# A change to a kernel

A Trainium2 kernel in raw Bass. Each change is traced through the code before it is run; then its result is given, and at the end why.

## The inputs

The reference program's inputs, by name, type and shape:

~~~text
x: float32 [3125, 64]
src: int32 [103125]
dst: int32 [103125]
edge_attr_64: float32 [103125, 64]
L0_gnn_enc_node_w: float32 [64, 64]
L0_gnn_enc_node_b: float32 [64]
L0_gnn_enc_edge_w: float32 [64, 64]
L0_gnn_enc_edge_b: float32 [64]
L0_gnn_ln_g: float32 [4, 64]
L0_gnn_ln_b: float32 [4, 64]
L0_gnn_mlp1_w: float32 [4, 64, 128]
L0_gnn_mlp1_b: float32 [4, 128]
L0_gnn_mlp_ln_g: float32 [4, 128]
L0_gnn_mlp_ln_b: float32 [4, 128]
L0_gnn_mlp2_w: float32 [4, 128, 64]
L0_gnn_mlp2_b: float32 [4, 64]
L0_gnn_t: float32 [4]
~~~

## The kernel

This version passes the check below. Parts that the changes do not touch are left out, as marked.

~~~python
import concourse.bass as bass
from concourse import mybir
from contextlib import ExitStack
P = 128
F = 64
HID = 128
LAYERS = 4
NODES = 3125
EDGES = 103125
NT = -(-NODES // P)
NP_ROWS = NT * P
HALVES = 2
CH = 1024
KT = CH // P
BANK = 512
SLOTS = 3
XS = 2
PB = 4
EA = -(-EDGES // HALVES)
EB = EDGES - EA
COLS = -(-EA // BANK) * BANK
NCH = -(-COLS // CH)
ROWS = P // HALVES
RC = COLS // ROWS
SKIP = (COLS - EA) // P
CHUNK_ROWS = P * HALVES * KT
BOUNDARY_ROW = NCH * CHUNK_ROWS
ZERO_ROW = BOUNDARY_ROW + 1
TABLE_ROWS = BOUNDARY_ROW + 2
EPS_MSG = 1e-7
LN_EPS = 1e-5
BIG = 1.5e38
FAR = 1 << 20
GROUPS = [(0, 4), (4, 4), (8, 4), (12, 4), (16, 4), (20, 3), (23, 2)]
NG = len(GROUPS)
TG = 4
H0_GROUPS = [(0, 7), (7, 7), (14, 7), (21, 4)]
KEEP_PIECES = [(0, 4), (4, 20), (20, 64)]
KEY_SLOTS = 3
assert ROWS * RC == COLS and sum(n for _, n in GROUPS) == NT and sum(n for _, n in H0_GROUPS) == NT
def width(c):
    return min(CH, COLS - c * CH)
def tiles(c):
    return width(c) // P
def pieces(c):
    return 2 * (width(c) // BANK)
def first_tile(c):
    return SKIP if c == 0 else 0
PIECES_BEFORE = [0]
for _c in range(NCH):
    PIECES_BEFORE.append(PIECES_BEFORE[-1] + pieces(_c))
GATHERS_BEFORE = [[0] for _ in range(SLOTS)]
for _c in range(NCH):
    GATHERS_BEFORE[_c % SLOTS].append(GATHERS_BEFORE[_c % SLOTS][-1] + HALVES * (tiles(_c) - first_tile(_c)))
assert NCH % SLOTS == 0
def gnn_kernel(nc, x_nodes, x_t, dst_stream, src_tiles, attr_t, enc_node_w, enc_node_b, enc_edge_w, enc_edge_b,
               ln_g, ln_b, mlp1, mlp_ln_g, mlp_ln_b, mlp2_w, mlp2_b, t_in,
               z_table, rows_table, keep_dram, keys_dram, out):
    f32, i32, u8 = mybir.dt.float32, mybir.dt.int32, mybir.dt.uint8
    ALU, ACT, AX = mybir.AluOpType, mybir.ActivationFunctionType, mybir.AxisListType
    dst_now = [dst_stream[h, 1:1 + COLS].rearrange("(r c) -> r c", c=RC) for h in range(HALVES)]
    dst_before = [dst_stream[h, 0:COLS].rearrange("(r c) -> r c", c=RC) for h in range(HALVES)]
    z_rows = z_table.rearrange("(t p) f -> p t f", p=P)
    rows_by_chunk = rows_table[0:BOUNDARY_ROW, :].rearrange("(c p h k) e -> c p h (k e)", c=NCH, p=P, h=HALVES)
    with ExitStack() as ctx:
        def sb(name, shape, dt=f32):
            return ctx.enter_context(nc.sbuf_tensor(name, shape, dt))
        def slots(name, n, shape, dt=f32):
            return [sb(f"{name}{s}", shape, dt) for s in range(n)]
        def sem(name):
            return ctx.enter_context(nc.semaphore(name))
        def sems(name, n):
            return [sem(f"{name}{s}") for s in range(n)]
        ident = sb("ident", [P, P])
# ... lines 75 to 98 left out
        carry = slots("carry", SLOTS, [P, 2])
        state_all = sb("state_all", [P, 2, 2, CH])
        state = [state_all[:, s] for s in range(2)]
        rows_all = sb("rows_all", [P, 2, HALVES, KT, 2, F])
        rows = [rows_all[:, s] for s in range(2)]
        below = state_all[:, :, :, :].rearrange("p a b c -> p (a b c)")[:, 0:NT * P].rearrange("p (t r) -> p t r", r=P)
        xT = rows_all[:, :, :, :, :, :].rearrange("p s h k q f -> p (s h k q f)")[0:F + 1, 0:NP_ROWS]
        ends = sb("ends", [1, 3 * P])
        ends_max = sb("ends_max", [1, F])
        ends_shift = sb("ends_shift", [1, P])
        ends_exp = sb("ends_exp", [1, P])
        ends_w = sb("ends_w", [1, 2, P])
        ends_row = sb("ends_row", [1, 2, F])
        zero_row = sb("zero_row", [1, 2 * F])
        x_sb = sb("x_sb", [P, NT, F])
        z_sb = sb("z_sb", [P, NT, F])
        h_sb = sb("h_sb", [P, NT, F])
        agg = sb("agg", [P, NT, 2 * F])
        na = slots("na", 2, [P, TG, F])
        nb = slots("nb", 2, [P, TG, F])
# ... lines 119 to 127 left out
        var1, sd1, rstd1 = (slots(n, 2, [P, TG]) for n in ("var1", "sd1", "rstd1"))
        var2, sd2, rstd2 = (slots(n, 2, [P, TG]) for n in ("var2", "sd2", "rstd2"))
        var3, sd3, rstd3, mean3 = (slots(n, 2, [P, TG]) for n in ("var3", "sd3", "rstd3", "mean3"))
        agg_flat = agg[:, :, :].rearrange("p t e -> p (t e)")
        keys = agg_flat[:, 0:RC]
        key_rows = [agg_flat[:, (1 + i) % KEY_SLOTS * RC:((1 + i) % KEY_SLOTS + 1) * RC] for i in range(KEY_SLOTS)]
        dnow = msg[0][:, 0:RC].bitcast(i32)
# ... lines 135 to 144 left out
        at_end = sb("at_end", [P, NT])
# ... lines 146 to 151 left out
        cnt_eq = sb("cnt_eq", [P, NT])
        in_b = sb("in_b", [P, NT])
        pos_f = sb("pos_f", [P, NT])
        col_i = sb("col_i", [P, NT], i32)
        chunk_i = sb("chunk_i", [P, NT], i32)
        tile_i = sb("tile_i", [P, NT], i32)
        lane_i = sb("lane_i", [P, NT], i32)
        chunk_f = sb("chunk_f", [P, NT])
        tile_f = sb("tile_f", [P, NT])
        lane_f = sb("lane_f", [P, NT])
        pos_i = sb("pos_i", [P, NT], i32)
        X = [ctx.enter_context(nc.psum_tensor(f"X{s}", [P, CH], f32)) for s in range(XS)]
        pt = [ctx.enter_context(nc.psum_tensor(f"pt{s}", [P, BANK], f32)) for s in range(PB)]
        in_bank = [X[0][:, s * BANK:(s + 1) * BANK] for s in range(2)]
        hid_bank = [X[1][:, s * BANK:(s + 1) * BANK] for s in range(2)]
        turn_bank = [pt[0], pt[1]]
        conv_bank = [pt[2], pt[3]]
        h0_bank = [in_bank[0], in_bank[1], hid_bank[0], hid_bank[1]]
        settled = sem("settled")
        x_landed, dst_landed, consts_landed, consts_set = sem("x_landed"), sem("dst_landed"), sem("consts_landed"), sem("consts_set")
        params_landed, t_landed, idx_landed, nodes_landed = sem("params_landed"), sem("t_landed"), sem("idx_landed"), sem("nodes_landed")
        pool_set, ident_set, zero_stored = sem("pool_set"), sem("ident_set"), sem("zero_stored")
# ... lines 174 to 180 left out
        attr_landed, gathered, stored = sems("attr_landed", SLOTS), sems("gathered", SLOTS), sems("stored", 2)
        x_ready, msg_ready, tm_ready, pen_ready = sem("x_ready"), sem("msg_ready"), sem("tm_ready"), sem("pen_ready")
        run_max, seg_max, seg_copied, shifted = sem("run_max"), sem("seg_max"), sem("seg_copied"), sem("shifted")
        exp_ready, dropped, drop_exp, carry_ready = sem("exp_ready"), sem("dropped"), sem("drop_exp"), sem("carry_ready")
        weighted, den_ready, num_ready = sem("weighted"), sem("den_ready"), sem("num_ready")
        turned, rows_ready = sem("turned"), sem("rows_ready")
        ends_t, ends_shifted, ends_exped, ends_step = sem("ends_t"), sem("ends_shifted"), sem("ends_exped"), sem("ends_step")
        ends_ready, ends_stored = sem("ends_ready"), sem("ends_stored")
        agg_gathered = sems("agg_gathered", NG)
# ... lines 190 to 197 left out
        N_X, N_DST, N_CONST, N_PARAM = 3, 6, 3, 7
        PREP_CHUNKS = range(1, 1 + NT)
        @block.sync
        def _(sp):
# ... lines 202 to 213 left out
            def load_attr(g):
                if g >= SLOTS:
                    sp.wait_ge(x_ready, g - SLOTS + 1)
                c = g % NCH
                sp.dma_start(attr[g % SLOTS][:, 0:width(c)], attr_t[c * P:(c + 1) * P, 0:width(c)])\
                    .then_inc(attr_landed[g % SLOTS], 16)
# ... lines 220 to 245 left out
            sp.wait_ge(consts_set, 4)
            sp.dma_start(rows_table[ZERO_ROW:ZERO_ROW + 1, :], zero_row[:, :]).then_inc(zero_stored, 16)
            loaded = 3
            for layer in range(LAYERS):
                for c in range(NCH):
                    g = layer * NCH + c
                    while loaded <= min(g + SLOTS + 2, (layer + 1) * NCH + SLOTS - 1, LAYERS * NCH - 1):
                        load_attr(loaded)
                        loaded += 1
                    sp.wait_ge(rows_ready, layer * PIECES_BEFORE[NCH] + PIECES_BEFORE[c + 1])
                    if tiles(c) == KT or layer == 0:
                        sp.dma_start(rows_by_chunk[c], rows[g % 2].rearrange("p h k q f -> p h (k q f)"))\
                            .then_inc(stored[g % 2], 16)
                    else:
                        sp.dma_start(rows_by_chunk[c][:, :, 0:tiles(c) * 2 * F],
                                     rows[g % 2][:, :, 0:tiles(c)].rearrange("p h k q f -> p h (k q f)"))\
                            .then_inc(stored[g % 2], 16)
                    if c == NCH - 1:
                        sp.wait_ge(ends_ready, layer + 1)
                        sp.dma_start(rows_table[BOUNDARY_ROW:BOUNDARY_ROW + 1, :],
                                     ends_row[:, :, :].rearrange("o q f -> o (q f)")).then_inc(ends_stored, 16)
                if layer < LAYERS - 1:
                    for i, (t, n) in enumerate(GROUPS):
                        sp.wait_ge(z_ready, layer * NG + i + 1)
# ... lines 270 to 280 left out
        def _(pool):
            nc.gpsimd.memset(ident[:, :], 0.0).then_inc(ident_set, 1)
            pool.wait_ge(ident_set, 1)
            nc.gpsimd.affine_select(out=ident[:, :], in_=ident[:, :], compare_op=ALU.not_equal, fill=1.0, base=0,
                                    pattern=[[-1, P]], channel_multiplier=1).then_inc(ident_set, 1)
# ... lines 286 to 289 left out
            def settle():
                pool.sem_inc(settled, 1)
            def gather_keys(i):
                if i == 0:
                    pool.wait_ge(rows_found, 1)
                    pool.wait_ge(keys_stored, 16)
                if i >= KEY_SLOTS:
                    pool.wait_ge(keys_counted, i - KEY_SLOTS + 1)
                settle()
                pool.indirect_dma_start(out=key_rows[i % KEY_SLOTS], out_offset=None, in_=keys_dram,
                                        in_offset=bass.IndirectOffsetOnAxis(ap=row_i[:, i:i + 1], axis=0))\
                    .then_inc(keys_gathered[i % KEY_SLOTS], 16)
            for layer in range(LAYERS):
                if layer == 0:
                    pool.wait_ge(idx_landed, 16)
                    pool.wait_ge(z_stored, 16 * len(H0_GROUPS))
                else:
                    pool.wait_ge(z_stored, 16 * (len(H0_GROUPS) + layer * NG))
                for c in range(NCH):
                    g = layer * NCH + c
                    s = g % SLOTS
                    if g >= SLOTS:
                        pool.wait_ge(x_ready, g - SLOTS + 1)
                    settle()
                    for n in range(first_tile(c) * HALVES, tiles(c) * HALVES):
# ... lines 315 to 317 left out
                            .then_inc(gathered[s], 16)
                    if layer == 0 and c in PREP_CHUNKS:
                        gather_keys(c - PREP_CHUNKS[0])
                pool.wait_ge(stored[0], 16 * ((layer + 1) * NCH // 2 + ((layer + 1) * NCH) % 2))
                pool.wait_ge(stored[1], 16 * ((layer + 1) * NCH // 2))
                pool.wait_ge(ends_stored, 16 * (layer + 1))
                if layer == 0:
                    pool.wait_ge(zero_stored, 16)
                    pool.wait_ge(pos_ready, 1)
                settle()
                for i, (t0, n) in enumerate(GROUPS):
# ... lines 329 to 333 left out
        def _(pe):
            pe.wait_ge(x_landed, 16 * N_X)
            pe.wait_ge(consts_set, 3)
            for i, (t0, n) in enumerate(H0_GROUPS):
                for t in range(t0, t0 + n):
# ... lines 339 to 343 left out
            pe.wait_ge(consts_landed, 16 * N_CONST)
            pe.wait_ge(pool_set, 2)
            pe.wait_ge(h0_copied, len(H0_GROUPS))
            def edge_sum(layer, c):
                g = layer * NCH + c
                s = g % SLOTS
                pe.wait_ge(attr_landed[s], 16 * (g // SLOTS + 1))
                x = X[g % XS]
                if g >= XS:
                    pe.wait_ge(num_ready, g - XS + 1)
                for b in range(0, width(c), BANK):
                    nc.tensor.matmul(x[:, b:b + BANK], enc_edge2[:, :], attr[s][:, b:b + BANK], start=True, stop=False)
                pe.wait_ge(gathered[s], 16 * (layer * GATHERS_BEFORE[s][-1] + GATHERS_BEFORE[s][c // SLOTS + 1]))
                for k in range(tiles(c)):
                    last = nc.tensor.matmul(x[:, k * P:(k + 1) * P], gath[s][:, k * P:(k + 1) * P], ident[:, :],
                                            is_transpose=True, start=False, stop=((k + 1) * P % BANK == 0))
                last.then_inc(x_ready, 1)
            def turn_states(layer, c):
                g = layer * NCH + c
                done = layer * PIECES_BEFORE[NCH] + PIECES_BEFORE[c]
                for q in range(2):
                    if q == 0:
                        pe.wait_ge(den_ready, g + 1)
                    else:
                        pe.wait_ge(num_ready, g + 1)
                    for b in range(0, width(c), BANK):
                        bank = pt[done % PB]
                        if done >= PB:
                            pe.wait_ge(rows_ready, done - PB + 1)
                        for k in range(BANK // P):
                            last = nc.tensor.transpose(bank[:, k * P:(k + 1) * P],
                                                       state[g % 2][:, q, b + k * P:b + (k + 1) * P], ident[:, :])
                        last.then_inc(turned, 1)
                        done += 1
            def turn_in(q, i, n):
                pe.wait_ge(in_ready, q + 1)
                for k in range(n):
                    last = nc.tensor.transpose(in_bank[q % 2][0:F, k * P:(k + 1) * P], node_in[q % 2][:, k, :], ident[:, :])
                last.then_inc(in_t, 1)
            def hidden(q, i, n, layer):
                pe.wait_ge(in_copied, q + 1)
                for k in range(n):
                    last = nc.tensor.matmul(hid_bank[q % 2][:, k * HID:(k + 1) * HID], inT[q % 2][:, k * P:(k + 1) * P],
                                            w1[:, layer, :], start=True, stop=True)
                last.then_inc(hidden_ready, 1)
            def turn_hid(q, i, n):
                pe.wait_ge(hid_ready, q + 1)
                for k in range(n):
                    last = nc.tensor.transpose(turn_bank[q % 2][:, k * P:(k + 1) * P], hid[q % 2][:, k, :], ident[:, :])
                last.then_inc(hid_t, 1)
            def convolve(q, i, n, layer):
                pe.wait_ge(hid_copied, q + 1)
                for k in range(n):
                    last = nc.tensor.matmul(conv_bank[q % 2][:, k * F:(k + 1) * F], hidT[q % 2][:, k * P:(k + 1) * P],
                                            w2[:, layer, :], start=True, stop=True)
                last.then_inc(conv_ready, 1)
            for layer in range(LAYERS):
                if layer > 0:
                    pe.wait_ge(h_added, layer * NG)
                edge_sum(layer, 0)
                for c in range(1, NCH):
                    edge_sum(layer, c)
                    turn_states(layer, c - 1)
                turn_states(layer, NCH - 1)
                g = layer * NCH + NCH - 1
                w = width(NCH - 1)
                last_col = [seg[g % SLOTS][:, 1:2], state[g % 2][:, 0, w - 1:w], state[g % 2][:, 1, w - 1:w]]
                for n, col in enumerate(last_col):
                    last = nc.tensor.matmul(in_bank[1][0:1, n * P:(n + 1) * P], col, ident[:, :], start=True, stop=True)
                last.then_inc(ends_t, 1)
                if layer == 0:
                    pe.wait_ge(weights_ready, 1)
                for i in range(NG + 1):
                    q = layer * NG + i
# ... lines 418 to 426 left out
        def _(act):
            def penalties(layer, c):
                g = layer * NCH + c
                s = g % SLOTS
                w = width(c)
                if layer == 0:
                    for i, (a, b) in enumerate(KEEP_PIECES):
                        if a * RC <= c * CH + w:
                            act.wait_ge(keep_landed[i], 16 * HALVES)
                if g >= SLOTS:
                    act.wait_ge(seg_max, g - SLOTS + 1)
                nc.scalar.activation(pen[s][:, 0:w + 1], keep8[:, c * CH:c * CH + w + 1], ACT.Copy,
                                     scale=BIG, bias=-BIG).then_inc(pen_ready, 1)
            def messages(layer, c):
                g = layer * NCH + c
                s = g % SLOTS
                w = width(c)
                act.wait_ge(x_ready, g + 1)
                if g >= SLOTS:
                    act.wait_ge(weighted, g - SLOTS + 1)
                nc.scalar.activation(msg[s][:, 0:w], X[g % XS][:, 0:w], ACT.Relu, bias=edge_bias[:, :]).then_inc(msg_ready, 1)
                act.wait_ge(msg_ready, g + 1)
                nc.scalar.activation(X[g % XS][:, 0:w], msg[s][:, 0:w], ACT.Copy, scale=tcol[:, layer:layer + 1])\
                    .then_inc(tm_ready, 1)
            def exponents(layer, c):
                g = layer * NCH + c
                s = g % SLOTS
                w = width(c)
                before = width((c - 1) % NCH)
                act.wait_ge(seg_copied, g + 1)
                nc.scalar.activation(drop[s][:, 0:1], seg[(g - 1) % SLOTS][:, 1:2], ACT.Relu, bias=seg[s][:, 0:1], scale=-1.0)\
                    .then_inc(dropped, 1)
                act.wait_ge(dropped, g + 1)
                nc.scalar.activation(drop[s][:, 1:2], drop[s][:, 0:1], ACT.Exp, scale=-1.0).then_inc(drop_exp, 1)
                act.wait_ge(drop_exp, g + 1)
                if g > 0:
                    act.wait_ge(num_ready, g)
                nc.scalar.activation(carry[s][:, :], state[(g - 1) % 2][:, :, before - 1], ACT.Copy, scale=drop[s][:, 1:2])\
                    .then_inc(carry_ready, 1)
                act.wait_ge(shifted, g + 1)
                nc.scalar.activation(X[g % XS][:, 0:w], X[g % XS][:, 0:w], ACT.Exp).then_inc(exp_ready, 1)
            def copy_rows(layer, c):
                g = layer * NCH + c
                done = layer * PIECES_BEFORE[NCH] + PIECES_BEFORE[c]
                k = BANK // P
                if g >= 2:
                    act.wait_ge(stored[g % 2], 16 * (g // 2))
                for part in range(2):
                    for b in range(width(c) // BANK):
                        act.wait_ge(turned, done + 1)
                        nc.scalar.activation(rows[g % 2][:, :, b * k:(b + 1) * k, part, :].rearrange("p h k f -> p k h f"),
                                             pt[done % PB][:, :].rearrange("p (k h f) -> p k h f", k=k, h=HALVES),
                                             ACT.Copy).then_inc(rows_ready, 1)
                        done += 1
            def denominators(layer, i):
                t, n = GROUPS[i]
                act.wait_ge(agg_gathered[i], 16 * n * (layer + 1))
                nc.scalar.activation(nb[(layer * NG + i) % 2][:, 0:n, :], agg[:, t:t + n, 0:F], ACT.Copy, bias=1e-16)\
                    .then_inc(nb_ready, 1)
            def copy_in(q, n):
                act.wait_ge(in_t, q + 1)
                nc.scalar.activation(inT[q % 2][0:F, 0:n * P], in_bank[q % 2][0:F, 0:n * P], ACT.Copy).then_inc(in_copied, 1)
            def square_hidden(q, n):
                act.wait_ge(hidden_ready, q + 1)
                nc.scalar.activation(sq1[q % 2][:, 0:n, :], hid_bank[q % 2][:, 0:n * HID].rearrange("p (k e) -> p k e", k=n),
                                     ACT.Square).then_inc(hidden_sq, 1)
            def deviation(count, ready, var, sd, n, scale, done):
                act.wait_ge(ready, count)
                nc.scalar.activation(sd[:, 0:n], var[:, 0:n], ACT.Sqrt, bias=eps_col[:, :], scale=scale).then_inc(done, 1)
            def copy_hid(q, n, layer):
                act.wait_ge(hid_t, q + 1)
                nc.scalar.activation(hidT[q % 2][:, 0:n * P], turn_bank[q % 2][:, 0:n * P], ACT.Relu,
                                     bias=b1c[:, layer:layer + 1], scale=g1c[:, layer:layer + 1]).then_inc(hid_copied, 1)
            def square_h(q, t, n):
                act.wait_ge(h_added, q + 1)
                nc.scalar.activation(sq2[q % 2][:, 0:n, :], h_sb[:, t:t + n, :], ACT.Square).then_inc(h_sq, 1)
            def write_z(q, t, n):
                act.wait_ge(zn_ready, q + 1)
                nc.scalar.activation(z_sb[:, t:t + n, :], zn[q % 2][:, 0:n, :], ACT.Relu).then_inc(z_ready, 1)
            def square_y(i, n):
                act.wait_ge(y_ready, i + 1)
                nc.scalar.activation(sq3[i % 2][:, 0:n, :], yn[i % 2][:, 0:n, :], ACT.Square).then_inc(y_sq, 1)
            for i, (t, n) in enumerate(H0_GROUPS):
                act.wait_ge(h0_ready, i + 1)
                nc.scalar.activation(z_sb[:, t:t + n, :], h0_bank[i][:, 0:n * F].rearrange("p (t f) -> p t f", f=F), ACT.Copy)\
                    .then_inc(h0_copied, 1)
            act.wait_ge(consts_landed, 16 * N_CONST)
            act.wait_ge(consts_set, 5)
            for layer in range(LAYERS):
                for c in range(NCH):
                    if c == 0:
                        penalties(layer, 0)
                        if layer == 0:
                            act.wait_ge(t_landed, 16)
                    messages(layer, c)
                    if c >= 2:
                        copy_rows(layer, c - 2)
                    exponents(layer, c)
                    if c < NCH - 1:
                        penalties(layer, c + 1)
                copy_rows(layer, NCH - 2)
                copy_rows(layer, NCH - 1)
                act.wait_ge(ends_shifted, layer + 1)
                nc.scalar.activation(ends_exp[:, :], ends_shift[:, :], ACT.Exp).then_inc(ends_exped, 1)
                if layer == 0:
                    act.wait_ge(params_landed, 16 * N_PARAM)
                denominators(layer, 0)
                for i in range(NG + 3):
# ... lines 535 to 556 left out
        def _(dve):
            v = nc.vector
            class Steps:
                def __init__(self, s):
                    self.s, self.n = s, 0
                def mark(self, ins):
                    self.n += 1
                    ins.then_inc(self.s, 1)
                def wait(self):
                    dve.wait_ge(self.s, self.n)
                def link(self, ins):
                    self.mark(ins)
                    self.wait()
# ... lines 570 to 605 left out
            p.link(v.tensor_scalar(row_f[:, :], row_f[:, :], float(ROWS - 1), None, ALU.add))
            v.tensor_copy(row_i[:, :], row_f[:, :]).then_inc(rows_found, 1)
            p.link(v.memset(state[1][:, :, width(NCH - 1) - 1:width(NCH - 1)], 0.0))
            def softmax_sums(layer, c):
                g = layer * NCH + c
                s = g % SLOTS
                w = width(c)
                x = X[g % XS][:, 0:w]
                dve.wait_ge(tm_ready, g + 1)
                dve.wait_ge(pen_ready, g + 1)
                if g > 0:
                    dve.wait_ge(seg_copied, g)
                v.tensor_tensor_scan(out=x, data0=pen[s][:, 0:w], data1=x, initial=seg[(g - 1) % SLOTS][:, 1:2],
                                     op0=ALU.add, op1=ALU.max).then_inc(run_max, 1)
                dve.wait_ge(run_max, g + 1)
                v.tensor_tensor_scan(out=x[:, ::-1], data0=pen[s][:, 1:w + 1][:, ::-1], data1=x[:, ::-1],
                                     initial=-BIG, op0=ALU.add, op1=ALU.max).then_inc(seg_max, 1)
                dve.wait_ge(seg_max, g + 1)
                v.tensor_copy(seg[s][:, :], X[g % XS][:, 0:w:w - 1]).then_inc(seg_copied, 1)
                dve.wait_ge(seg_copied, g + 1)
                v.scalar_tensor_tensor(out=x, in0=msg[s][:, 0:w], scalar=tcol[:, layer:layer + 1], in1=x,
                                       op0=ALU.mult, op1=ALU.subtract).then_inc(shifted, 1)
                keep = keep8[:, c * CH:c * CH + w]
                dve.wait_ge(exp_ready, g + 1)
                dve.wait_ge(carry_ready, g + 1)
                if g >= 2:
                    dve.wait_ge(turned, layer * PIECES_BEFORE[NCH] + PIECES_BEFORE[c - 1] if c >= 1 else
                                layer * PIECES_BEFORE[NCH] - pieces(NCH - 1))
                v.tensor_tensor_scan(out=state[g % 2][:, 0, 0:w], data0=keep, data1=x, initial=carry[s][:, 0:1],
                                     op0=ALU.mult, op1=ALU.add).then_inc(den_ready, 1)
                dve.wait_ge(den_ready, g + 1)
                v.tensor_tensor(x, x, msg[s][:, 0:w], ALU.mult).then_inc(weighted, 1)
                dve.wait_ge(weighted, g + 1)
                v.tensor_tensor_scan(out=state[g % 2][:, 1, 0:w], data0=keep, data1=x, initial=carry[s][:, 1:2],
                                     op0=ALU.mult, op1=ALU.add).then_inc(num_ready, 1)
            def count_keys(i):
                dve.wait_ge(keys_gathered[i % KEY_SLOTS], 16 * (i // KEY_SLOTS + 1))
# ... lines 643 to 649 left out
            def find_positions():
# ... lines 651 to 655 left out
                p.link(v.tensor_tensor(pos_f[:, :], pos_f[:, :], cnt_le[:, :], ALU.add))
                p.link(v.scalar_tensor_tensor(out=pos_f[:, :], in0=in_b[:, :], scalar=float(-COLS), in1=pos_f[:, :],
                                              op0=ALU.mult, op1=ALU.add))
                p.link(v.tensor_copy(col_i[:, :], pos_f[:, :]))
                p.mark(v.tensor_single_scalar(chunk_i[:, :], col_i[:, :], CH.bit_length() - 1, ALU.arith_shift_right))
                p.mark(v.tensor_single_scalar(tile_i[:, :], col_i[:, :], CH - P, ALU.bitwise_and))
                p.link(v.tensor_single_scalar(lane_i[:, :], col_i[:, :], P - 1, ALU.bitwise_and))
                p.mark(v.tensor_copy(chunk_f[:, :], chunk_i[:, :]))
                p.mark(v.tensor_copy(tile_f[:, :], tile_i[:, :]))
                p.link(v.tensor_copy(lane_f[:, :], lane_i[:, :]))
                p.mark(v.tensor_scalar(tile_f[:, :], tile_f[:, :], 1.0 / P, None, ALU.mult))
                p.link(v.tensor_scalar(pos_f[:, :], chunk_f[:, :], float(CHUNK_ROWS), None, ALU.mult))
                p.link(v.scalar_tensor_tensor(out=pos_f[:, :], in0=lane_f[:, :], scalar=float(HALVES * KT), in1=pos_f[:, :],
                                              op0=ALU.mult, op1=ALU.add))
                p.link(v.scalar_tensor_tensor(out=pos_f[:, :], in0=in_b[:, :], scalar=float(KT), in1=pos_f[:, :],
                                              op0=ALU.mult, op1=ALU.add))
                p.link(v.tensor_tensor(pos_f[:, :], pos_f[:, :], tile_f[:, :], ALU.add))
                p.link(v.tensor_scalar(lane_f[:, :], pos_f[:, :], -1.0, float(BOUNDARY_ROW), ALU.mult, ALU.add))
                p.link(v.tensor_tensor(lane_f[:, :], lane_f[:, :], at_end[:, :], ALU.mult))
                p.link(v.tensor_tensor(pos_f[:, :], pos_f[:, :], lane_f[:, :], ALU.add))
                p.link(v.tensor_scalar(pos_f[:, :], pos_f[:, :], float(-ZERO_ROW), None, ALU.add))
                p.link(v.tensor_tensor(pos_f[:, :], pos_f[:, :], cnt_eq[:, :], ALU.mult))
                p.link(v.tensor_scalar(pos_f[:, :], pos_f[:, :], float(ZERO_ROW), None, ALU.add))
                v.tensor_copy(pos_i[:, :], pos_f[:, :]).then_inc(pos_ready, 1)
            def centre_weights():
                dve.wait_ge(params_landed, 16 * N_PARAM)
# ... lines 682 to 697 left out
            def merge_ends(layer):
                e = ns
                dve.wait_ge(ends_t, layer + 1)
                e.link(v.tensor_copy(ends[:, :], in_bank[1][0:1, 0:3 * P]))
                e.link(v.tensor_scalar(ends[:, F:P], ends[:, F:P], pen_same[0:1, :], None, ALU.add))
                e.link(v.tensor_tensor(ends_max[:, :], ends[:, 0:F], ends[:, F:P], ALU.max))
                e.mark(v.tensor_tensor(ends_shift[:, 0:F], ends[:, 0:F], ends_max[:, :], ALU.subtract))
                v.tensor_tensor(ends_shift[:, F:P], ends[:, F:P], ends_max[:, :], ALU.subtract).then_inc(ends_shifted, 1)
                dve.wait_ge(ends_exped, layer + 1)
                e.mark(v.tensor_tensor(ends_w[:, 0, :], ends[:, P:2 * P], ends_exp[:, :], ALU.mult))
                e.link(v.tensor_tensor(ends_w[:, 1, :], ends[:, 2 * P:3 * P], ends_exp[:, :], ALU.mult))
                v.tensor_tensor(ends_row[:, :, :], ends_w[:, :, 0:F], ends_w[:, :, F:P], ALU.add).then_inc(ends_ready, 1)
            def numerators(layer, i):
                t, n = GROUPS[i]
                s = (layer * NG + i) % 2
                dve.wait_ge(agg_gathered[i], 16 * n * (layer + 1))
                ns.mark(v.scalar_tensor_tensor(out=na[s][:, 0:n, :], in0=agg[:, t:t + n, 0:F], scalar=EPS_MSG,
                                               in1=agg[:, t:t + n, F:2 * F], op0=ALU.mult, op1=ALU.add))
            def root(count, ready, sd, rstd, n):
                dve.wait_ge(ready, count)
                ns.link(v.reciprocal(rstd[:, 0:n], sd[:, 0:n]))
            def scaled(dst, src, rstd, n, size):
                return v.tensor_tensor(dst, src, rstd[:, 0:n].unsqueeze(2).broadcast_to([P, n, size]), ALU.mult)
# ... lines 721 to 783 left out
            for layer in range(LAYERS):
# ... lines 785 to 793 left out
                        dve.wait_ge(h_added, layer * NG)
                        ns.link(v.tensor_tensor(h_sb[:, :, :], h_sb[:, :, :], b2[:, layer:layer + 1, :].broadcast_to([P, NT, F]),
                                                ALU.add))
                merge_ends(layer)
                nodes(layer)
def kernel(x, src, dst, edge_attr_64, L0_gnn_enc_node_w, L0_gnn_enc_node_b, L0_gnn_enc_edge_w, L0_gnn_enc_edge_b,
           L0_gnn_ln_g, L0_gnn_ln_b, L0_gnn_mlp1_w, L0_gnn_mlp1_b, L0_gnn_mlp_ln_g, L0_gnn_mlp_ln_b, L0_gnn_mlp2_w,
           L0_gnn_mlp2_b, L0_gnn_t):
    import numpy as np
    import concourse.bacc as bacc
    from concourse.bass_utils import run_bass_kernel_spmd
    def arr(a):
        return np.asarray(a)
    x, src, dst, attr = arr(x), arr(src), arr(dst), arr(edge_attr_64)
    x_pad = np.zeros((NP_ROWS, F), x.dtype)
    x_pad[:NODES] = x
    def streams(a, front):
        s = np.zeros((HALVES, front + COLS) + a.shape[1:], a.dtype)
        s[0, front + COLS - EA:] = a[:EA]
        s[1, front + COLS - EB:] = a[EA:][::-1]
        return s
    def chunked(a):
        s = np.zeros((HALVES, NCH * CH) + a.shape[2:], a.dtype)
        s[:, :COLS] = a
        return s.reshape((HALVES, NCH) + ((CH,) if a.ndim > 2 else (KT, P)) + a.shape[2:])
    dst_s = streams(dst, 1)
    dst_s[0, :1 + COLS - EA] = -1
    dst_s[1, :1 + COLS - EB] = FAR
    dst_s[0, 0], dst_s[1, 0] = -2, 2 * FAR
    src_s = chunked(streams(src, 0)).transpose(3, 1, 2, 0).reshape(P, NCH * KT * HALVES)
    attr_s = chunked(streams(attr, 0)).transpose(1, 0, 3, 2).reshape(NCH * P, CH)
    nxt = list(range(1, LAYERS)) + [0]
    mlp1 = np.concatenate([arr(L0_gnn_mlp1_w), arr(L0_gnn_mlp1_b)[:, None, :]], axis=1)
    arrays = {
        "x_nodes": x_pad.reshape(NT, P, F).transpose(1, 0, 2),
        "x_t": x_pad.T,
        "dst_stream": dst_s,
        "src_tiles": src_s,
        "attr_t": attr_s,
        "enc_node_w": arr(L0_gnn_enc_node_w),
        "enc_node_b": arr(L0_gnn_enc_node_b).reshape(1, F),
        "enc_edge_w": arr(L0_gnn_enc_edge_w),
        "enc_edge_b": np.concatenate([arr(L0_gnn_enc_edge_b)] * HALVES).reshape(P, 1),
        "ln_g": arr(L0_gnn_ln_g)[nxt].reshape(1, LAYERS, F),
        "ln_b": arr(L0_gnn_ln_b)[nxt].reshape(1, LAYERS, F),
        "mlp1": mlp1.transpose(1, 0, 2),
        "mlp_ln_g": arr(L0_gnn_mlp_ln_g).T,
        "mlp_ln_b": arr(L0_gnn_mlp_ln_b).T,
        "mlp2_w": arr(L0_gnn_mlp2_w).transpose(1, 0, 2),
        "mlp2_b": arr(L0_gnn_mlp2_b).reshape(1, LAYERS, F),
        "t_in": arr(L0_gnn_t).reshape(1, LAYERS),
    }
    arrays = {k: np.ascontiguousarray(a) for k, a in arrays.items()}
    nc = bacc.Bacc("TRN2", target_bir_lowering=False, num_devices=1)
    args = [nc.dram_tensor(k, a.shape, mybir.dt.from_np(a.dtype), kind="ExternalInput").ap() for k, a in arrays.items()]
    f32 = mybir.dt.float32
    args.append(nc.dram_tensor("z_table", (NP_ROWS, F), f32).ap())
    args.append(nc.dram_tensor("rows_table", (TABLE_ROWS, 2 * F), f32).ap())
    args.append(nc.dram_tensor("keep_dram", (P, RC), mybir.dt.uint8).ap())
    args.append(nc.dram_tensor("keys_dram", (P, RC), f32).ap())
    args.append(nc.dram_tensor("y_out", (NODES, F), f32, kind="ExternalOutput").ap())
    gnn_kernel(nc, *args)
    r = run_bass_kernel_spmd(nc, [arrays], core_ids=[0])
    return r.results[0]["y_out"]
~~~

## The check

Each version is built for the chip and then run in the instruction-level simulator with its race detector on. The run must end, and the outputs must be finite and agree with the reference within bounds. A version can fail by a data race, a semaphore race, a deadlock, NaN or inf, wrong values, a read of memory that it has not written, or a refusal by the build. The simulator fills memory that was never written with NaN and refuses most reads of bytes that still belong to an earlier tile.

## Change 1, to the kernel above

~~~diff
--- before.py
+++ after.py
@@ -14,8 +14,11 @@
 KT = CH // P
 BANK = 512
 SLOTS = 3
-XS = 2
-PB = 4
+XS = 3
+SQ = 32
+NSQ = CH // SQ
+FB = F // SQ
+NSTORE = P // SQ
 EA = -(-EDGES // HALVES)
 EB = EDGES - EA
 COLS = -(-EA // BANK) * BANK
@@ -23,8 +26,7 @@
 ROWS = P // HALVES
 RC = COLS // ROWS
 SKIP = (COLS - EA) // P
-CHUNK_ROWS = P * HALVES * KT
-BOUNDARY_ROW = NCH * CHUNK_ROWS
+BOUNDARY_ROW = NCH * CH * HALVES
 ZERO_ROW = BOUNDARY_ROW + 1
 TABLE_ROWS = BOUNDARY_ROW + 2
 EPS_MSG = 1e-7
@@ -42,13 +44,8 @@
     return min(CH, COLS - c * CH)
 def tiles(c):
     return width(c) // P
-def pieces(c):
-    return 2 * (width(c) // BANK)
 def first_tile(c):
     return SKIP if c == 0 else 0
-PIECES_BEFORE = [0]
-for _c in range(NCH):
-    PIECES_BEFORE.append(PIECES_BEFORE[-1] + pieces(_c))
 GATHERS_BEFORE = [[0] for _ in range(SLOTS)]
 for _c in range(NCH):
     GATHERS_BEFORE[_c % SLOTS].append(GATHERS_BEFORE[_c % SLOTS][-1] + HALVES * (tiles(_c) - first_tile(_c)))
@@ -61,7 +58,7 @@
     dst_now = [dst_stream[h, 1:1 + COLS].rearrange("(r c) -> r c", c=RC) for h in range(HALVES)]
     dst_before = [dst_stream[h, 0:COLS].rearrange("(r c) -> r c", c=RC) for h in range(HALVES)]
     z_rows = z_table.rearrange("(t p) f -> p t f", p=P)
-    rows_by_chunk = rows_table[0:BOUNDARY_ROW, :].rearrange("(c p h k) e -> c p h (k e)", c=NCH, p=P, h=HALVES)
+    rows_by_chunk = rows_table[0:BOUNDARY_ROW, :].rearrange("(c b i h) (f e) -> c (h f) i b e", c=NCH, i=SQ, h=HALVES, f=FB)
     with ExitStack() as ctx:
         def sb(name, shape, dt=f32):
             return ctx.enter_context(nc.sbuf_tensor(name, shape, dt))
@@ -99,16 +96,16 @@
         carry = slots("carry", SLOTS, [P, 2])
         state_all = sb("state_all", [P, 2, 2, CH])
         state = [state_all[:, s] for s in range(2)]
-        rows_all = sb("rows_all", [P, 2, HALVES, KT, 2, F])
+        rows_all = sb("rows_all", [P, 2, NSQ, 2, SQ])
         rows = [rows_all[:, s] for s in range(2)]
         below = state_all[:, :, :, :].rearrange("p a b c -> p (a b c)")[:, 0:NT * P].rearrange("p (t r) -> p t r", r=P)
-        xT = rows_all[:, :, :, :, :, :].rearrange("p s h k q f -> p (s h k q f)")[0:F + 1, 0:NP_ROWS]
+        xT = rows_all[:, :, :, :, :].rearrange("p s b q j -> p (s b q j)")[0:F + 1, 0:NP_ROWS]
         ends = sb("ends", [1, 3 * P])
         ends_max = sb("ends_max", [1, F])
         ends_shift = sb("ends_shift", [1, P])
         ends_exp = sb("ends_exp", [1, P])
         ends_w = sb("ends_w", [1, 2, P])
-        ends_row = sb("ends_row", [1, 2, F])
+        ends_row = sb("ends_row", [1, FB, 2, SQ])
         zero_row = sb("zero_row", [1, 2 * F])
         x_sb = sb("x_sb", [P, NT, F])
         z_sb = sb("z_sb", [P, NT, F])
@@ -128,6 +125,7 @@
         var1, sd1, rstd1 = (slots(n, 2, [P, TG]) for n in ("var1", "sd1", "rstd1"))
         var2, sd2, rstd2 = (slots(n, 2, [P, TG]) for n in ("var2", "sd2", "rstd2"))
         var3, sd3, rstd3, mean3 = (slots(n, 2, [P, TG]) for n in ("var3", "sd3", "rstd3", "mean3"))
+        agg_parts = agg[:, :, :].rearrange("p t (f q j) -> p t f q j", q=2, j=SQ)
         agg_flat = agg[:, :, :].rearrange("p t e -> p (t e)")
         keys = agg_flat[:, 0:RC]
         key_rows = [agg_flat[:, (1 + i) % KEY_SLOTS * RC:((1 + i) % KEY_SLOTS + 1) * RC] for i in range(KEY_SLOTS)]
@@ -152,20 +150,14 @@
         cnt_eq = sb("cnt_eq", [P, NT])
         in_b = sb("in_b", [P, NT])
         pos_f = sb("pos_f", [P, NT])
-        col_i = sb("col_i", [P, NT], i32)
-        chunk_i = sb("chunk_i", [P, NT], i32)
-        tile_i = sb("tile_i", [P, NT], i32)
-        lane_i = sb("lane_i", [P, NT], i32)
-        chunk_f = sb("chunk_f", [P, NT])
-        tile_f = sb("tile_f", [P, NT])
-        lane_f = sb("lane_f", [P, NT])
+        to_end = sb("to_end", [P, NT])
         pos_i = sb("pos_i", [P, NT], i32)
         X = [ctx.enter_context(nc.psum_tensor(f"X{s}", [P, CH], f32)) for s in range(XS)]
-        pt = [ctx.enter_context(nc.psum_tensor(f"pt{s}", [P, BANK], f32)) for s in range(PB)]
+        pt = [ctx.enter_context(nc.psum_tensor(f"pt{s}", [P, BANK], f32)) for s in range(2)]
         in_bank = [X[0][:, s * BANK:(s + 1) * BANK] for s in range(2)]
         hid_bank = [X[1][:, s * BANK:(s + 1) * BANK] for s in range(2)]
-        turn_bank = [pt[0], pt[1]]
-        conv_bank = [pt[2], pt[3]]
+        turn_bank = [X[2][:, s * BANK:(s + 1) * BANK] for s in range(2)]
+        conv_bank = [pt[0], pt[1]]
         h0_bank = [in_bank[0], in_bank[1], hid_bank[0], hid_bank[1]]
         settled = sem("settled")
         x_landed, dst_landed, consts_landed, consts_set = sem("x_landed"), sem("dst_landed"), sem("consts_landed"), sem("consts_set")
@@ -183,7 +175,7 @@
         run_max, seg_max, seg_copied, shifted = sem("run_max"), sem("seg_max"), sem("seg_copied"), sem("shifted")
         exp_ready, dropped, drop_exp, carry_ready = sem("exp_ready"), sem("dropped"), sem("drop_exp"), sem("carry_ready")
         weighted, den_ready, num_ready = sem("weighted"), sem("den_ready"), sem("num_ready")
-        turned, rows_ready = sem("turned"), sem("rows_ready")
+        den_turned, rows_ready = sem("den_turned"), sem("rows_ready")
         ends_t, ends_shifted, ends_exped, ends_step = sem("ends_t"), sem("ends_shifted"), sem("ends_exped"), sem("ends_step")
         ends_ready, ends_stored = sem("ends_ready"), sem("ends_stored")
         agg_gathered = sems("agg_gathered", NG)
@@ -252,18 +244,15 @@
                     while loaded <= min(g + SLOTS + 2, (layer + 1) * NCH + SLOTS - 1, LAYERS * NCH - 1):
                         load_attr(loaded)
                         loaded += 1
-                    sp.wait_ge(rows_ready, layer * PIECES_BEFORE[NCH] + PIECES_BEFORE[c + 1])
-                    if tiles(c) == KT or layer == 0:
-                        sp.dma_start(rows_by_chunk[c], rows[g % 2].rearrange("p h k q f -> p h (k q f)"))\
-                            .then_inc(stored[g % 2], 16)
-                    else:
-                        sp.dma_start(rows_by_chunk[c][:, :, 0:tiles(c) * 2 * F],
-                                     rows[g % 2][:, :, 0:tiles(c)].rearrange("p h k q f -> p h (k q f)"))\
-                            .then_inc(stored[g % 2], 16)
+                    sp.wait_ge(rows_ready, g + 1)
+                    n = width(c) // SQ
+                    for a in range(NSTORE):
+                        sp.dma_start(rows_by_chunk[c, a, :, 0:n, :],
+                                     rows[g % 2][a * SQ:(a + 1) * SQ, 0:n].rearrange("i b q j -> i b (q j)")).then_inc(stored[g % 2], 16)
                     if c == NCH - 1:
                         sp.wait_ge(ends_ready, layer + 1)
                         sp.dma_start(rows_table[BOUNDARY_ROW:BOUNDARY_ROW + 1, :],
-                                     ends_row[:, :, :].rearrange("o q f -> o (q f)")).then_inc(ends_stored, 16)
+                                     ends_row[:, :, :, :].rearrange("o f q j -> o (f q j)")).then_inc(ends_stored, 16)
                 if layer < LAYERS - 1:
                     for i, (t, n) in enumerate(GROUPS):
                         sp.wait_ge(z_ready, layer * NG + i + 1)
@@ -318,8 +307,8 @@
                             .then_inc(gathered[s], 16)
                     if layer == 0 and c in PREP_CHUNKS:
                         gather_keys(c - PREP_CHUNKS[0])
-                pool.wait_ge(stored[0], 16 * ((layer + 1) * NCH // 2 + ((layer + 1) * NCH) % 2))
-                pool.wait_ge(stored[1], 16 * ((layer + 1) * NCH // 2))
+                pool.wait_ge(stored[0], 16 * NSTORE * ((layer + 1) * NCH // 2 + ((layer + 1) * NCH) % 2))
+                pool.wait_ge(stored[1], 16 * NSTORE * ((layer + 1) * NCH // 2))
                 pool.wait_ge(ends_stored, 16 * (layer + 1))
                 if layer == 0:
                     pool.wait_ge(zero_stored, 16)
@@ -358,23 +347,6 @@
                     last = nc.tensor.matmul(x[:, k * P:(k + 1) * P], gath[s][:, k * P:(k + 1) * P], ident[:, :],
                                             is_transpose=True, start=False, stop=((k + 1) * P % BANK == 0))
                 last.then_inc(x_ready, 1)
-            def turn_states(layer, c):
-                g = layer * NCH + c
-                done = layer * PIECES_BEFORE[NCH] + PIECES_BEFORE[c]
-                for q in range(2):
-                    if q == 0:
-                        pe.wait_ge(den_ready, g + 1)
-                    else:
-                        pe.wait_ge(num_ready, g + 1)
-                    for b in range(0, width(c), BANK):
-                        bank = pt[done % PB]
-                        if done >= PB:
-                            pe.wait_ge(rows_ready, done - PB + 1)
-                        for k in range(BANK // P):
-                            last = nc.tensor.transpose(bank[:, k * P:(k + 1) * P],
-                                                       state[g % 2][:, q, b + k * P:b + (k + 1) * P], ident[:, :])
-                        last.then_inc(turned, 1)
-                        done += 1
             def turn_in(q, i, n):
                 pe.wait_ge(in_ready, q + 1)
                 for k in range(n):
@@ -400,11 +372,8 @@
             for layer in range(LAYERS):
                 if layer > 0:
                     pe.wait_ge(h_added, layer * NG)
-                edge_sum(layer, 0)
-                for c in range(1, NCH):
+                for c in range(NCH):
                     edge_sum(layer, c)
-                    turn_states(layer, c - 1)
-                turn_states(layer, NCH - 1)
                 g = layer * NCH + NCH - 1
                 w = width(NCH - 1)
                 last_col = [seg[g % SLOTS][:, 1:2], state[g % 2][:, 0, w - 1:w], state[g % 2][:, 1, w - 1:w]]
@@ -465,23 +434,11 @@
                     .then_inc(carry_ready, 1)
                 act.wait_ge(shifted, g + 1)
                 nc.scalar.activation(X[g % XS][:, 0:w], X[g % XS][:, 0:w], ACT.Exp).then_inc(exp_ready, 1)
-            def copy_rows(layer, c):
-                g = layer * NCH + c
-                done = layer * PIECES_BEFORE[NCH] + PIECES_BEFORE[c]
-                k = BANK // P
-                if g >= 2:
-                    act.wait_ge(stored[g % 2], 16 * (g // 2))
-                for part in range(2):
-                    for b in range(width(c) // BANK):
-                        act.wait_ge(turned, done + 1)
-                        nc.scalar.activation(rows[g % 2][:, :, b * k:(b + 1) * k, part, :].rearrange("p h k f -> p k h f"),
-                                             pt[done % PB][:, :].rearrange("p (k h f) -> p k h f", k=k, h=HALVES),
-                                             ACT.Copy).then_inc(rows_ready, 1)
-                        done += 1
             def denominators(layer, i):
                 t, n = GROUPS[i]
                 act.wait_ge(agg_gathered[i], 16 * n * (layer + 1))
-                nc.scalar.activation(nb[(layer * NG + i) % 2][:, 0:n, :], agg[:, t:t + n, 0:F], ACT.Copy, bias=1e-16)\
+                nc.scalar.activation(nb[(layer * NG + i) % 2][:, 0:n, :].rearrange("p t (f j) -> p t f j", f=FB),
+                                     agg_parts[:, t:t + n, :, 0, :], ACT.Copy, bias=1e-16)\
                     .then_inc(nb_ready, 1)
             def copy_in(q, n):
                 act.wait_ge(in_t, q + 1)
@@ -519,13 +476,9 @@
                         if layer == 0:
                             act.wait_ge(t_landed, 16)
                     messages(layer, c)
-                    if c >= 2:
-                        copy_rows(layer, c - 2)
                     exponents(layer, c)
                     if c < NCH - 1:
                         penalties(layer, c + 1)
-                copy_rows(layer, NCH - 2)
-                copy_rows(layer, NCH - 1)
                 act.wait_ge(ends_shifted, layer + 1)
                 nc.scalar.activation(ends_exp[:, :], ends_shift[:, :], ACT.Exp).then_inc(ends_exped, 1)
                 if layer == 0:
@@ -606,6 +559,13 @@
             p.link(v.tensor_scalar(row_f[:, :], row_f[:, :], float(ROWS - 1), None, ALU.add))
             v.tensor_copy(row_i[:, :], row_f[:, :]).then_inc(rows_found, 1)
             p.link(v.memset(state[1][:, :, width(NCH - 1) - 1:width(NCH - 1)], 0.0))
+            def turn_numerators(layer, c):
+                g = layer * NCH + c
+                w = width(c)
+                dve.wait_ge(num_ready, g + 1)
+                dve.wait_ge(den_turned, g + 1)
+                v.transpose(rows[g % 2][:, 0:w // SQ, 1, :], state[g % 2][:, 1, 0:w].rearrange("p (b j) -> p b j", j=SQ))\
+                    .then_inc(rows_ready, 1)
             def softmax_sums(layer, c):
                 g = layer * NCH + c
                 s = g % SLOTS
@@ -625,16 +585,21 @@
                 dve.wait_ge(seg_copied, g + 1)
                 v.scalar_tensor_tensor(out=x, in0=msg[s][:, 0:w], scalar=tcol[:, layer:layer + 1], in1=x,
                                        op0=ALU.mult, op1=ALU.subtract).then_inc(shifted, 1)
+                if c > 0:
+                    turn_numerators(layer, c - 1)
                 keep = keep8[:, c * CH:c * CH + w]
                 dve.wait_ge(exp_ready, g + 1)
                 dve.wait_ge(carry_ready, g + 1)
                 if g >= 2:
-                    dve.wait_ge(turned, layer * PIECES_BEFORE[NCH] + PIECES_BEFORE[c - 1] if c >= 1 else
-                                layer * PIECES_BEFORE[NCH] - pieces(NCH - 1))
+                    dve.wait_ge(rows_ready, g - 1)
                 v.tensor_tensor_scan(out=state[g % 2][:, 0, 0:w], data0=keep, data1=x, initial=carry[s][:, 0:1],
                                      op0=ALU.mult, op1=ALU.add).then_inc(den_ready, 1)
                 dve.wait_ge(den_ready, g + 1)
                 v.tensor_tensor(x, x, msg[s][:, 0:w], ALU.mult).then_inc(weighted, 1)
+                if g >= 2:
+                    dve.wait_ge(stored[g % 2], 16 * NSTORE * (g // 2))
+                v.transpose(rows[g % 2][:, 0:w // SQ, 0, :], state[g % 2][:, 0, 0:w].rearrange("p (b j) -> p b j", j=SQ))\
+                    .then_inc(den_turned, 1)
                 dve.wait_ge(weighted, g + 1)
                 v.tensor_tensor_scan(out=state[g % 2][:, 1, 0:w], data0=keep, data1=x, initial=carry[s][:, 1:2],
                                      op0=ALU.mult, op1=ALU.add).then_inc(num_ready, 1)
@@ -656,23 +621,11 @@
                 p.link(v.tensor_tensor(pos_f[:, :], pos_f[:, :], cnt_le[:, :], ALU.add))
                 p.link(v.scalar_tensor_tensor(out=pos_f[:, :], in0=in_b[:, :], scalar=float(-COLS), in1=pos_f[:, :],
                                               op0=ALU.mult, op1=ALU.add))
-                p.link(v.tensor_copy(col_i[:, :], pos_f[:, :]))
-                p.mark(v.tensor_single_scalar(chunk_i[:, :], col_i[:, :], CH.bit_length() - 1, ALU.arith_shift_right))
-                p.mark(v.tensor_single_scalar(tile_i[:, :], col_i[:, :], CH - P, ALU.bitwise_and))
-                p.link(v.tensor_single_scalar(lane_i[:, :], col_i[:, :], P - 1, ALU.bitwise_and))
-                p.mark(v.tensor_copy(chunk_f[:, :], chunk_i[:, :]))
-                p.mark(v.tensor_copy(tile_f[:, :], tile_i[:, :]))
-                p.link(v.tensor_copy(lane_f[:, :], lane_i[:, :]))
-                p.mark(v.tensor_scalar(tile_f[:, :], tile_f[:, :], 1.0 / P, None, ALU.mult))
-                p.link(v.tensor_scalar(pos_f[:, :], chunk_f[:, :], float(CHUNK_ROWS), None, ALU.mult))
-                p.link(v.scalar_tensor_tensor(out=pos_f[:, :], in0=lane_f[:, :], scalar=float(HALVES * KT), in1=pos_f[:, :],
+                p.link(v.scalar_tensor_tensor(out=pos_f[:, :], in0=pos_f[:, :], scalar=float(HALVES), in1=in_b[:, :],
                                               op0=ALU.mult, op1=ALU.add))
-                p.link(v.scalar_tensor_tensor(out=pos_f[:, :], in0=in_b[:, :], scalar=float(KT), in1=pos_f[:, :],
-                                              op0=ALU.mult, op1=ALU.add))
-                p.link(v.tensor_tensor(pos_f[:, :], pos_f[:, :], tile_f[:, :], ALU.add))
-                p.link(v.tensor_scalar(lane_f[:, :], pos_f[:, :], -1.0, float(BOUNDARY_ROW), ALU.mult, ALU.add))
-                p.link(v.tensor_tensor(lane_f[:, :], lane_f[:, :], at_end[:, :], ALU.mult))
-                p.link(v.tensor_tensor(pos_f[:, :], pos_f[:, :], lane_f[:, :], ALU.add))
+                p.link(v.tensor_scalar(to_end[:, :], pos_f[:, :], -1.0, float(BOUNDARY_ROW), ALU.mult, ALU.add))
+                p.link(v.tensor_tensor(to_end[:, :], to_end[:, :], at_end[:, :], ALU.mult))
+                p.link(v.tensor_tensor(pos_f[:, :], pos_f[:, :], to_end[:, :], ALU.add))
                 p.link(v.tensor_scalar(pos_f[:, :], pos_f[:, :], float(-ZERO_ROW), None, ALU.add))
                 p.link(v.tensor_tensor(pos_f[:, :], pos_f[:, :], cnt_eq[:, :], ALU.mult))
                 p.link(v.tensor_scalar(pos_f[:, :], pos_f[:, :], float(ZERO_ROW), None, ALU.add))
@@ -706,13 +659,16 @@
                 dve.wait_ge(ends_exped, layer + 1)
                 e.mark(v.tensor_tensor(ends_w[:, 0, :], ends[:, P:2 * P], ends_exp[:, :], ALU.mult))
                 e.link(v.tensor_tensor(ends_w[:, 1, :], ends[:, 2 * P:3 * P], ends_exp[:, :], ALU.mult))
-                v.tensor_tensor(ends_row[:, :, :], ends_w[:, :, 0:F], ends_w[:, :, F:P], ALU.add).then_inc(ends_ready, 1)
+                v.tensor_tensor(ends_row[:, :, :, :].rearrange("o f q j -> o q f j"),
+                                ends_w[:, :, 0:F].rearrange("o q (f j) -> o q f j", f=FB),
+                                ends_w[:, :, F:P].rearrange("o q (f j) -> o q f j", f=FB), ALU.add).then_inc(ends_ready, 1)
             def numerators(layer, i):
                 t, n = GROUPS[i]
                 s = (layer * NG + i) % 2
                 dve.wait_ge(agg_gathered[i], 16 * n * (layer + 1))
-                ns.mark(v.scalar_tensor_tensor(out=na[s][:, 0:n, :], in0=agg[:, t:t + n, 0:F], scalar=EPS_MSG,
-                                               in1=agg[:, t:t + n, F:2 * F], op0=ALU.mult, op1=ALU.add))
+                ns.mark(v.scalar_tensor_tensor(out=na[s][:, 0:n, :].rearrange("p t (f j) -> p t f j", f=FB),
+                                               in0=agg_parts[:, t:t + n, :, 0, :], scalar=EPS_MSG,
+                                               in1=agg_parts[:, t:t + n, :, 1, :], op0=ALU.mult, op1=ALU.add))
             def root(count, ready, sd, rstd, n):
                 dve.wait_ge(ready, count)
                 ns.link(v.reciprocal(rstd[:, 0:n], sd[:, 0:n]))
@@ -794,6 +750,7 @@
                         dve.wait_ge(h_added, layer * NG)
                         ns.link(v.tensor_tensor(h_sb[:, :, :], h_sb[:, :, :], b2[:, layer:layer + 1, :].broadcast_to([P, NT, F]),
                                                 ALU.add))
+                turn_numerators(layer, NCH - 1)
                 merge_ends(layer)
                 nodes(layer)
 def kernel(x, src, dst, edge_attr_64, L0_gnn_enc_node_w, L0_gnn_enc_node_b, L0_gnn_enc_edge_w, L0_gnn_enc_edge_b,
~~~

### Trace

1. The diff, hunk by hunk.
 - Constants: `XS = 3`, `SQ = 32`, `NSQ`, `FB = 2`, `NSTORE = 4`; `PB`, `pieces`, `PIECES_BEFORE` and `CHUNK_ROWS` go, and `BOUNDARY_ROW` is respelled.
 - `rows_by_chunk`, `rows_all`, `xT`, `ends_row`: new row layout; `agg_parts` is a new view of `agg`; seven small SBUF tensors are replaced by `to_end`.
 - PSUM: three `X` tensors, two `pt` tensors; `turn_bank` moves to `X[2]`, `conv_bank` to `pt[0..1]`.
 - Semaphores: `turned` becomes `den_turned`; `rows_ready` now counts chunks.
 - sync: four stores per chunk; pool: `stored` waits scaled by `NSTORE`.
 - PE: `turn_states` and its calls removed. ACT: `copy_rows` removed, `denominators` re-viewed.
 - DVE: `turn_numerators` and a denominator transpose added; `find_positions`, `merge_ends` and `numerators` re-indexed.

2. Numbers. EA = 51563, COLS = 101·512 = 51712, NCH = 51, and the last width is 512. 51 % 3 = 0, so each layer starts with g % 3 = 0, and c = 48, 49, 50 use X[0], X[1], X[2]. `BOUNDARY_ROW` = 51·1024·2 = 104448, the same as 51·128·2·8.

3. PSUM space: X is 3 × 4 KiB, or 6 banks, and pt is 2 banks. The total is 8 per partition, which the Trainium skill gives as the size. SBUF: `rows_all` was 2·2·8·2·64 = 4096 floats and is now 2·32·2·32 = 4096. `xT` needs 3200 of them. The small tensors shrink, so space closes.

4. Is the row layout consistent? With 32×32 block transposes, partition a·32+i, block b of `rows` holds feature lane j of partition group a at column b·32+i. Group a = h·2+f. The DRAM view places that at row c·2048 + b·64 + i·2 + h, column f·64 + q·32 + j. Since c·2048 + b·64 + i·2 = 2·column, the row is 2·column + h. The new `find_positions` line computes `pos_f * HALVES + in_b`, which is the same. The dimensions (h f) merge: strides 128 and 64 with f = 2. The Trainium skill's VectorE page says DVE transposes 32×32 blocks into SBUF, and here source and destination are both SBUF f32.
 Readers: `agg_parts` "(f q j)" matches, and `ends_row` [1, f, q, j] is flattened in the same order. `find_positions` is partly left out; its printed lines agree.

5. The last chunk stores n = 16 blocks per group. Rows 103424..104447 are never written. Positions from `find_positions` are meant to lie below COLS, so row index below 103424, or at the boundary or zero row, both of which are written. This closes as far as the printed lines go.

6. Reuse of `rows`. The denominator transpose of g waits `stored[g % 2]` ≥ 64·(g//2). For g = 2 that is 64: the four stores of g = 0. For g = 50 it is 1600, chunks 0..48 even. Could DMAs of two chunks fill one count? The stores of g wait `rows_ready` ≥ g+1, which follows the transposes of g, which follow the full count of g-2; only four share a semaphore at a time. The pool's layer 0 waits are 64·26 and 64·25, matching 26 even and 25 odd chunks.

7. Reuse of `state`. The denominator scan of g waits `rows_ready` ≥ g-1, reached by `turn_numerators` of g-2, which itself waits `den_turned` ≥ g-1. Both transposes of that slot have finished. ACT's carry read of state[(g-2) % 2] is for g-1, and DVE waited `carry_ready` ≥ g in the previous chunk. At c = 0 of the next layer, the previous layer's `turn_numerators(layer, NCH - 1)` stands before `merge_ends`. Closed by `dve.wait_ge(rows_ready, g - 1)`.

8. Does the DVE order hang? In chunk c, `turn_numerators(layer, c - 1)` needs `num_ready` ≥ g and `den_turned` ≥ g, both issued in the previous chunk. ACT needs `shifted`, which is issued before it. No cycle appears.

9. X reuse. `edge_sum` waits `num_ready` ≥ g-2 for g ≥ 3, which is the last reader of X[g % 3] for g-3. For g = 3 it waits for 1. Correct for the `edge_sum` writes themselves.

10. The waits that left with `turn_states`: `den_ready` ≥ g+1, `num_ready` ≥ g+1, and one on `rows_ready`. Which later PE instruction relied on them? After the loop the PE code is
 `last_col = [seg[g % SLOTS][:, 1:2], state[g % 2][:, 0, w - 1:w], state[g % 2][:, 1, w - 1:w]]`
 followed by three `nc.tensor.matmul(in_bank[1][0:1, ...], col, ident...)`. These lines are printed contiguously, with no wait between the loop and the matmuls. Before, `turn_states(layer, NCH - 1)` ended by waiting `num_ready` ≥ g+1, so chunk 50 was complete.

11. What has PE waited for now? Layer 0, g = 50: `edge_sum(0, 50)` waits `attr_landed`, `num_ready` ≥ 48 (chunks 0..47 done) and `gathered[2]`. Does the gather imply more? Pool waits `x_ready` ≥ 48, a PE increment, so it tells PE nothing about DVE progress that PE had not already waited for itself. The x_ready increment of chunk 50 is PE's own; the DVE work of chunk 50 can only begin after it.
 So DVE's writes `v.tensor_copy(seg[s]...)`, the denominator scan into state[0][:, 0, 511] and the numerator scan into state[0][:, 1, 511] for g = 50 come after `x_ready` and several ACT and DVE steps, while PE's matmuls follow immediately. Nothing orders PE's reads against these writes. The engines have their own instruction streams and synchronise only through semaphores, as the Trainium skill's architecture overview says.

12. Output side: `in_bank[1]` is X[0][:, 512:1024], holding chunk 48 (48 % 3 = 0). PE knows only `num_ready` ≥ 48, so chunk 47 is done and chunk 48 may still be in its ACT exponent or DVE scans over X[0][:, 0:1024]. The ends matmul writes that bank meanwhile: unordered PSUM access in one bank and quadrant, which the PSUM page treats as a collision. With XS = 2 the removed wait covered this as well.

13. Remaining places. `merge_ends` waits `ends_t`, so DVE reads after PE, but that only orders the product. DVE executes all chunks before `merge_ends`, so there is no deadlock. `turn_bank` on X[2] in the node phase comes after gathers that depend on all stores, hence on `rows_ready` for chunk 50. `conv_bank` on the `pt` banks has no edge-phase user left. The node loop is partly left out and does not bear on step 11.

14. Weighing. The layout, slot counts and new waits hold. The end-of-layer matmuls lost the `num_ready` wait that guarded both their operands and their output bank; the conflict is present on every schedule, first in layer 0. Stale values would also follow, but the unordered accesses come first. The forecast is a data race between PE and DVE (and ACT) on `state`, `seg` and X[0].

Verdict before the run: it fails with a data race (chance of passing: 3 in 100).

### Result

The version failed with a data race.

~~~text
PsumBankConflict: PSUM bank conflict (core 0): PE WRITE(X0) and the earlier Activation WRITE(X0) both use PSUM bank 1, partitions 0-31, and nothing orders them: the earlier instruction is Activation instruction #347 and engine PE is only synchronized with Activation instructions through #340.
Prior Instruction I-16231 : ACT Activation wait:S[shifted]>=49 out=[dt.float32@X0_set:[[1024, 128], [1, 1024]]] in=[dt.float32@X0_set:[[1024, 128], [1, 1024]], 0, 1, 0] func=ActivationFunctionType.Exp  update:S[exp_ready]++1
Current Instruction I-12811 :  PE Matmult out=[dt.float32@X0_set+512:[[1024, 1], [1, 128]]] in=[dt.float32@ident_set:[[128, 128], [1, 128]], dt.float32@seg2_set+1:[[2, 128], [1, 1]]] start_tensor_calc=True stop_tensor_calc=True tile_size=(128, 32) tile_position=(0, 0) 
~~~

## Trying a fix

Steps 10 to 12 found this: the Exp waiting on `shifted` for 49 is chunk 48's, in X0, and I-12811 is the first ends matmul, with operand `seg2`, into bank 1. PE needs `num_ready` at `g + 1` before the three matmuls, covering both operands and bank.

~~~diff
--- before.py
+++ after.py
@@ -377,4 +377,5 @@
                 g = layer * NCH + NCH - 1
                 w = width(NCH - 1)
+                pe.wait_ge(num_ready, g + 1)
                 last_col = [seg[g % SLOTS][:, 1:2], state[g % 2][:, 0, w - 1:w], state[g % 2][:, 1, w - 1:w]]
                 for n, col in enumerate(last_col):
~~~

For layer 0 the wait asks for 51, which the last numerator scan supplies without needing the ends matmuls, so no cycle forms. It also covers chunk 50's use of X[2] before `turn_bank`. Space is unchanged. The remaining risk is the table: the change dropped layer 0's full-width store of the last chunk, so rows 103424 to 104447 stay unwritten, which matters if the gather is checked over the whole table. Passing is still more likely. Chance of passing: 77 in 100.

The patched version passed the check.

The run confirms that the one wait ends the reported conflict, and it shows no second fault; the patched version was not run on a chip. The patch cures the fault: it makes only the ends matmuls, which read chunk 50's results, wait for that chunk, and every part of the change stays. Rows 103424 to 104447 stay unwritten, and the check did not refuse that.

## Why change 1 failed

Two engines may not use one PSUM bank in the same quadrant at once, and here only a semaphore can order PE against ACT. In the earlier passing kernel `turn_states(layer, NCH - 1)` waited `pe.wait_ge(num_ready, g + 1)` before its last transposes, ahead of the ends matmuls. The change deleted that wait with `turn_states`, so in layer 0 PE reached the ends matmuls having waited for `num_ready` only up to 48, that is for chunks 0 to 47.

The fault could show on a chip too. The PSUM page says that such an overlap raises an error and can corrupt data. The code also leaves the operand reads unordered with DVE's writes of chunk 50.

The trace in hindsight. The forecast was right, and steps 10 to 12, which decided it, hold. The failing run settles the bank conflict of step 12, with ACT's Exp as the partner. The operand race of step 11 on `seg` and `state` follows from the code, but no run reported it, and the patched version's wait removes it. Step 5 rested on the partly left-out `find_positions`, and it did not weigh the removed full-width store under `tiles(c) == KT or layer == 0`. The patched version passed without that store, so its absence is no fault under this check. Step 4 leaned on `find_positions` as well, and step 13 on the partly left-out node loop; the pass bears out both as far as the check reaches.

To carry over. When a change moves work off an engine and deletes its block, list each wait in that block and check what later instructions on that engine relied on it, for operands and for the PSUM bank they write. Recount the remaining waits with the new number of slots.
